# A change to a kernel

A Trainium2 kernel in raw Bass for eight cores. Each change is traced through the code before it is run; then its result is given, and at the end why.

## The inputs

From the reference program:

~~~python
kernel_name = 'mk_cond_resid_d4_seqx_r8_c6db6d'
~~~

The reference program's inputs, by name, type and shape, before any split over the cores:

~~~text
x: float32 [8, 128, 512]
itok_B_1_7: int32 [8]
itok_Bx16_0_63: int32 [8, 16]
itok_B_207_1644: int32 [8]
itok_B_0_2: int32 [8]
pos_BxS: int32 [8, 128]
itok_B_0_7: int32 [8]
mask_BxS_bf1: bool [8, 128]
L0_cond_weight: float32 [512, 512]
L0_cond_bias: float32 [512]
L0_cond_lora_a_weights: float32 [8, 16, 512]
L0_cond_lora_b_weights: float32 [8, 512, 16]
L0_cond_scaling_factors: float32 [8]
L1_cond_Wq: float32 [4096, 512]
L1_cond_Wk: float32 [1024, 512]
L1_cond_Wv: float32 [1024, 512]
L1_cond_Wo: float32 [512, 4096]
L1_cond_q_norm_w: float32 [128]
L1_cond_k_norm_w: float32 [128]
L1_cond_k_cache: float32 [64, 32, 8, 128]
L1_cond_v_cache: float32 [64, 32, 8, 128]
L2_cond_W: float32 [512, 512]
L2_cond_lora_A: float32 [5, 512, 32]
L2_cond_lora_B_w: float32 [512, 32]
L3_cond_wq: float32 [512, 4096]
L3_cond_wk: float32 [512, 1024]
L3_cond_wv: float32 [512, 1024]
L3_cond_wo: float32 [4096, 512]
L3_cond_aq: float32 [8, 512, 16]
L3_cond_bq: float32 [8, 16, 4096]
L3_cond_ak: float32 [8, 512, 16]
L3_cond_bk: float32 [8, 16, 1024]
L3_cond_av: float32 [8, 512, 16]
L3_cond_bv: float32 [8, 16, 1024]
L3_cond_ao: float32 [8, 4096, 16]
L3_cond_bo: float32 [8, 16, 512]
~~~

## The kernel

This version passes the check below. Parts that the changes do not touch are left out, as marked.

~~~python
from contextlib import ExitStack
import numpy as np
import concourse.bass as bass
from concourse import mybir
F32 = mybir.dt.float32
F32R = mybir.dt.float32r
I32 = mybir.dt.int32
U8 = mybir.dt.uint8
ALU = mybir.AluOpType
ACT = mybir.ActivationFunctionType
NCORES = 8
B, S, DM = 8, 128, 512
P = 128
CH = DM // P
HD = 128
HALF = HD // 2
G, HG = 8, 4
QW = HG * HD
KVW = 2 * HD
PW = QW + KVW
PAGES, PSIZE, NPP = 64, 32, 16
CACHE = NPP * PSIZE
CC = CACHE // P
KEYS = CACHE + S
KH = KEYS // 2
NCH = CC + 1
GPG = 2
ADAPTERS0, ADAPTERS2, ADAPTERS3 = 8, 5, 8
RANK0, RANK2, RANK3 = 16, 32, 16
OW = DM + RANK3
OH = OW // 2
BLOCK = 32
STACK = 3 * BLOCK
# ... lines 34 to 40 left out
PI_1 = 6.28125
PI_2 = round((TWO_PI - PI_1) * 2.0**21) / 2.0**21
PI_3 = TWO_PI - PI_1 - PI_2
SIN_MAX = 3.1415925
# ... lines 45 to 50 stand in the diff
class Pair:
    def __init__(self, hi, lo):
        self.hi, self.lo = hi, lo
    def __getitem__(self, key):
        return Pair(self.hi[key], self.lo[key])
class AttentionSems:
    def __init__(self, sem, layer):
        self.q_done = sem(layer + "_q_done")
        self.kv_done = sem(layer + "_kv_done")
        self.q_sb = sem(layer + "_q_sb")
        self.kv_sb = sem(layer + "_kv_sb")
        self.v_hi = sem(layer + "_v_hi")
# ... lines 63 to 99 left out
class DenseSems:
    def __init__(self, sem, layer):
        self.a_in = sem(layer + "_a_in")
        self.a_hi = sem(layer + "_a_hi")
        self.a_split = sem(layer + "_a_split")
        self.b_in = sem(layer + "_b_in")
        self.low_done = sem(layer + "_low_done")
        self.low_sb = sem(layer + "_low_sb")
        self.sum_done = sem(layer + "_sum_done")
        self.x_added = sem(layer + "_x_added")
def build(nc, d, out):
    with ExitStack() as ctx:
# ... lines 112 to 117 left out
        def sem(name):
            return ctx.enter_context(nc.semaphore(name))
        x = sb("x", [P, DM])
        xT = pair("xT", [P, CH, S])
        xT_f = sb("xT_f", [P, CH, S])
        w_in_st = sb("w_in_st", [P, IN_SLOTS, PW])
        w_in = pair("w_in", [P, 2, CH, PW])
        w_out = sb("w_out", [P, OUT_GROUPS, HG, OW])
        kv_st = sb("kv_st", [P, 2, CC, GPG * KVW])
        v = pair("v", [P, 2, NCH, HD])
        kT = pair("kT", [P, KEYS])
        qT = pair("qT", [P, QW])
# ... lines 130 to 140 left out
        mask1 = sb("mask1", [P, KEYS])
# ... lines 142 to 149 left out
        freqs = sb("freqs", [P, 2, HALF])
        ang = probs[:, 0, 0:2 * HALF]
        turns, part = (probs[:, 1, i * 4 * HALF:(i + 1) * 4 * HALF].rearrange("p (k e) -> p k e", k=2) for i in range(2))
        args = probs[:, 3, 0:4 * HALF].rearrange("p (k e) -> p k e", k=2)
        sines = sb("sines", [P, 2, 2, HALF])
        norm_w = sb("norm_w", [P, 4, HALF])
        norm_n = sb("norm_n", [P, 2, HALF])
        key_i = probs[:, 2, 0:CACHE].bitcast(I32)
        key_f = rope_b[:, 0:CACHE]
# ... lines 159 to 161 left out
        a0 = sb("a0", [P, CH * RANK0])
        a2_st = sb("a2_st", [P, CH * RANK2])
        a2 = pair("a2", [P, CH * RANK2])
        a3_st = sb("a3_st", [P, CH * 3 * RANK3])
        a3 = pair("a3", [P, CH, 2 * BLOCK])
        b_dense = sb("b_dense", [RANK2, DM + 1])
        lora_scale = b_dense[0:RANK0, DM:DM + 1]
# ... lines 169 to 171 left out
        b3 = sb("b3", [STACK, 2, PW], F32R)
# ... lines 173 to 179 left out
        tp0, tp1, pq, po = ps("tp0"), ps("tp1"), ps("pq"), ps("po")
        sc = [ps("sc0", 1024), ps("sc1", 1024)]
        kcT_ps, qT_ps, kT_ps1, kT_ps3 = (sc[1][:, 512:1024], sc[1][:, 0:QW], sc[0][:, 512:512 + S],
                                         tp1[:, KVW:KVW + S])
        pkv = tp1[:, 0:KVW]
        o_ps1, o_ps3 = pq[:], sc[1][:, 512:1024]
        po2 = sc[0][:, 512:512 + OH]
        pT_ps = [tp0[:], tp1[:], sc[0][:, 0:512], tp0[:], tp1[:]]
        dense_ps = sc[0][:, 0:DM]
        low3_ps = tp0[0:2 * BLOCK, 0:S]
        flipped = [bank[:, 0:2 * S].rearrange("p (c s) -> p c s", c=2) for bank in (tp0, tp1)]
# ... lines 191 to 196 stand in the diff
        kv_in = [sem("kv_in0"), sem("kv_in1")]
        b3_placed = [sem("b3_placed0"), sem("b3_placed1")]
        b3_in, b3_zeroed, b3_hi_made, b3_split = (sem(n) for n in ("b3_in", "b3_zeroed", "b3_hi_made", "b3_split"))
        a3_in, ao_in, bo_in = (sem(n) for n in ("a3_in", "ao_in", "bo_in"))
# ... lines 201 to 204 left out
        norms_made, a3_zeroed, a3_hi, a3_split = (sem(n) for n in (
            "norms_made", "a3_zeroed", "a3_hi", "a3_split"))
# ... lines 207 to 210 left out
            "final_low", "final_t", "final_sb", "final_sum", "x_final", "out_stored"))
        D0, A1, D2, A3 = DenseSems(sem, "d0"), CachedSems(sem, "a1"), DenseSems(sem, "d2"), AdaptedSems(sem, "a3")
        def out_arrived(m, h):
            return w_out_arrived[m % OUT_GROUPS][h], 16 * (m // OUT_GROUPS + 1)
# ... lines 215 to 222 stand in the diff
            else:
                A, g = (A1, n - WQKV1_AT) if n < W2_AT else (A3, n - WQKV3_AT)
                eng.wait_ge(A.q_done, g + 1)
                eng.wait_ge(A.kv_done, g + 1)
        def split_count(n):
            return n - FIRST_SPLIT + 1
        def wait_in_free(eng, n):
            if n - 2 >= FIRST_SPLIT:
                wait_multiplied(eng, n - 2)
        def in_hi(eng, copy, n, c):
            slot, arrived = in_slot(n, c)
            wait_in_free(eng, n)
            eng.wait_ge(w_in_arrived[slot], arrived)
            w = in_width(n)
            copy(w_in.hi[:, n % 2, c, 0:w], w_in_st[:, slot, 0:w]).then_inc(w_in_hi[c], 1)
        def in_lo(eng, ops, n, c):
            slot, _ = in_slot(n, c)
            eng.wait_ge(w_in_hi[c], split_count(n))
            w = in_width(n)
            ops.tensor_tensor(w_in.lo[:, n % 2, c, 0:w], w_in_st[:, slot, 0:w],
                              w_in.hi[:, n % 2, c, 0:w].bitcast(F32), ALU.subtract)\
               .then_inc(w_in_split[c], 1)
        def wait_out_free(eng, m, h):
            used = m - OUT_GROUPS
            if used >= 0:
                A, g = (A1, used) if used < G else (A3, used - G)
                eng.wait_ge(A.out_done, HG * g + h + 1)
        def three(outp, left, right, start, stop):
            nc.tensor.matmul(outp, left.hi, right.hi, start=start, stop=False)
            nc.tensor.matmul(outp, left.hi, right.lo, start=False, stop=False)
            return nc.tensor.matmul(outp, left.lo, right.hi, start=False, stop=stop)
        def normalise(ops, first, end):
            p = probs[:, first:end, :]
            r = recip[:, first:end].rearrange("p (h o) -> p h o", o=1).to_broadcast([P, end - first, KEYS])
            return ops.tensor_tensor(p, p, r, ALU.mult)
        def o_of(g):
            return roped[:, 0:QW] if g == G - 1 else oT[:]
        def kv_of(g, at, width):
            lo = (g % GPG) * KVW + at
            return kv_st[:, (g // GPG) % 2, :, lo:lo + width]
        def kv_arrived(g):
            return kv_in[(g // GPG) % 2], 16 * CC * (g // GPG // 2 + 1)
        block = ctx.enter_context(nc.Block())
# ... lines 266 to 275 stand in the diff
                    if used >= FIRST_SPLIT:
                        sp.wait_ge(w_in_split[c], split_count(used))
# ... lines 278 to 283 stand in the diff
            def place_b3(g):
                if g >= 2:
                    sp.wait_ge(A3.q_done, g - 1)
                    sp.wait_ge(A3.kv_done, g - 1)
                for i, part in enumerate((b3_lo, b3_hi, b3_hi)):
                    for below, lo, hi in ((0, 0, QW + HD), (RANK3, QW + HD, PW)):
                        at = i * BLOCK + below
# ... lines 291 to 306 stand in the diff
                    sp.wait_ge(b3_split, 1)
                    sp.wait_ge(b3_zeroed, 1)
                    place_b3(0)
                    place_b3(1)
                load_in(WQKV1_AT + g + 4)
                load_out(g + 1)
            load_in(WQKV3_AT + 3)
            for g in range(G - 1):
                if g + 2 < G:
                    place_b3(g + 2)
                if g + 4 < G:
                    load_in(WQKV3_AT + g + 4)
                load_out(G + g + 1)
            for half in range(2):
                at = slice(half * DM // 2, (half + 1) * DM // 2)
                sp.wait_ge(x_final, half + 1)
                sp.dma_start(out[:, at], x[:, at]).then_inc(out_stored, 16)
            sp.wait_ge(out_stored, 32)
        @block.tensor
        def _(pe):
# ... lines 327 to 330 left out
            def keep_warm(n):
                transposes([(po[:, 0:P], ident[:])] * n)
# ... lines 333 to 336 left out
                    transposes([(flipped[half][:, i], x[:, (2 * half + i) * P:(2 * half + i + 1) * P])
                                for i in range(2)]).then_inc(t_done, 1)
            def low_rank(bank, a, cols, last_of):
# ... lines 340 to 353 stand in the diff
            def weigh(bank, n, lo, hi, stop, flips=None, between=None):
                for c in range(CH):
                    if flips is not None:
                        pe.wait_ge(t_hi, 2 * (flips - 2) - 1 + c // 2)
                    pe.wait_ge(w_in_split[c], split_count(n))
                    w = w_in[:, n % 2, c, lo:hi]
                    nc.tensor.matmul(bank, xT.hi[:, c], w.hi, start=(c == 0), stop=False)
                    nc.tensor.matmul(bank, xT.hi[:, c], w.lo, start=False, stop=False)
                if flips is not None:
                    pe.wait_ge(t_lo, 2 * (flips - 2))
                if between is not None:
                    between()
                for c in range(CH):
                    last = nc.tensor.matmul(bank, xT.lo[:, c], w_in.hi[:, n % 2, c, lo:hi],
                                            start=False, stop=stop and c == CH - 1)
                return last
            def dense0():
                def low_ranks():
                    pe.wait_ge(D0.a_in, 16)
                    for c in range(CH):
                        last = nc.tensor.matmul(tp1[0:RANK0, 0:S], a0[:, c * RANK0:(c + 1) * RANK0], xT_f[:, c],
                                                start=(c == 0), stop=(c == CH - 1))
                    last.then_inc(D0.low_done, 1)
                weigh_whole(dense_ps, W0_AT, 0, DM, False, 1, low_ranks)
                pe.wait_ge(D0.b_in, 16)
                pe.wait_ge(bias_in, 16)
                pe.wait_ge(half_made, 1)
                pe.wait_ge(D0.low_sb, 1)
                nc.tensor.matmul(dense_ps, low[0:RANK0 + 1], b_dense[0:RANK0 + 1, 0:DM], start=False, stop=True)\
                    .then_inc(D0.sum_done, 1)
                keep_warm(4)
                flip_x(D0.x_added)
                keep_warm(5)
            def dense2():
# ... lines 388 to 390 left out
                weigh(dense_ps, W2_AT, 0, DM, False, 3, low_ranks)
                pe.wait_ge(D2.b_in, 16)
                pe.wait_ge(D2.low_sb, 1)
                nc.tensor.matmul(dense_ps, low[0:RANK2], b_dense[0:RANK2, 0:DM], start=False, stop=True)\
                    .then_inc(D2.sum_done, 1)
                flip_x(D2.x_added)
                keep_warm(5)
            def attention(A, cached):
                first_in, first_out = (WQKV1_AT, 0) if cached else (WQKV3_AT, G)
                o_ps, kT_ps = (o_ps1, kT_ps1) if cached else (o_ps3, kT_ps3)
# ... lines 401 to 404 left out
                        .then_inc(A.kc_t, 1)
                def project_kv(g):
                    n = first_in + g
# ... lines 408 to 413 stand in the diff
                    if not cached:
                        if g == 0:
                            pe.wait_ge(low3_hi, 5)
                            pe.wait_ge(low3_lo, 2)
# ... lines 418 to 429 stand in the diff
                    if not cached:
                        if g == 0:
                            pe.wait_ge(low3_hi, 3)
                            pe.wait_ge(low3_lo, 1)
                        pe.wait_ge(b3_placed[g % 2], B3_PLACED * (g // 2 + 1))
                        last = nc.tensor.matmul(pq[:], low3[:, 0], b3[:, g % 2, 0:QW], start=False, stop=True)
                    last.then_inc(A.q_done, 1)
                def low_ranks3():
                    pe.wait_ge(a3_split, 2)
                    for c in range(CH):
                        last = three(low3_ps, a3[:, c], xT[:, c], c == 0, c == CH - 1)
                    last.then_inc(low3_done, 1)
                def flip_q(g):
                    pe.wait_ge(A.roped_done, 2 if cached and g == 0 else 2 * g + 1)
                    transposes([(qT_ps[:, h * P:(h + 1) * P], roped[:, h * HD:(h + 1) * HD])
                                for h in range(HG)]).then_inc(A.qk_t, 1)
                def flip_k(g):
                    pe.wait_ge(A.roped_done, 2 * g + 2)
                    if not cached:
                        pe.wait_ge(A.v_hi, g + 1)
                    transposes([(kT_ps, roped[:, QW:QW + HD])]).then_inc(A.qk_t, 1)
                def scores(g, heads):
                    for h in heads:
                        q = qT[:, h * HD:(h + 1) * HD]
                        if cached:
                            if h >= 2:
                                pe.wait_ge(A.masked, HG * g + h - 1)
                            for i, (ql, kr) in enumerate(((q.hi, kT.hi), (q.hi, kT.lo), (q.lo, kT.hi))):
# ... lines 458 to 465 left out
                    if not cached:
                        last.then_inc(A.score_done, 1)
                def project_out(g, heads):
                    banks = ((po[:], 0, DM),) if cached else ((po[:, 0:OH], 0, OH), (po2, OH, OW))
                    m = first_out + g
                    pe.wait_ge(A.o_sb, g + 1)
                    if not cached:
                        pe.wait_ge(A.ao_sb, g + 1)
                    for h in heads:
                        pe.wait_ge(*out_arrived(m, h))
                        for bank, lo, hi in banks:
                            last = nc.tensor.matmul(bank, o_of(g)[:, h * HD:(h + 1) * HD], w_out[:, m % OUT_GROUPS, h, lo:hi],
# ... lines 478 to 484 left out
                def times_v(g, c, chunks):
                    if c == 0:
                        if cached and g > 0:
                            pe.wait_ge(A.q_sb, min(g + 2, G))
                            pe.wait_ge(A.rope_a, min(g + 3, G + 1))
                        if cached:
                            pe.wait_ge(A.vc_lo, g + 1)
                        pe.wait_ge(A.v_lo, g + 1)
                    pe.wait_ge(A.p_lo, chunks * g + c + 1)
                    three(po[:] if cached and g == 0 else o_ps, v[:, g % 2, c if cached else CC], pT[:, c % 3], c == 0, c == chunks - 1)\
                        .then_inc(A.pv_done, 1)
                def step1(g):
                    last = g == G - 1
                    if g == 1:
                        pe.wait_ge(x1_hi, 1)
                        pe.wait_ge(x1_lo, 1)
# ... lines 501 to 511 stand in the diff
                        project_out(g - 1, [0, 1, 2])
                    pe.wait_ge(A.scaled, 2 * g + (1 if last else 2))
                    if last:
# ... lines 515 to 517 left out
                    if not last:
                        pe.wait_ge(A.kv_sb, g + 2)
                        pe.wait_ge(A.v_hi, g + 2)
# ... lines 521 to 537 left out
                def step3(g):
# ... lines 539 to 541 left out
                    if not last:
                        project_q(g + 1)
# ... lines 544 to 546 left out
                    if not last:
                        project_kv(g + 1)
# ... lines 549 to 559 left out
                    times_v(g, 0, 1)
                    if last:
                        project_out(g - 1, [3])
                    if g == 0:
# ... lines 564 to 587 stand in the diff
            dense2()
            attention(A3, False)
            pe.wait_ge(final_low, 1)
            nc.tensor.matmul(tp0[0:RANK3, 0:S], o_low[:], ident[:], start=True, stop=True,
# ... lines 592 to 594 left out
            for half in range(2):
                at = slice(half * DM // 2, (half + 1) * DM // 2)
                nc.tensor.matmul((tp1, pq)[half][:, 0:DM // 2], o_lowT, b_dense[0:RANK3, at], start=True, stop=True)\
                    .then_inc(final_sum, 1)
        @block.scalar
        def _(act):
            def copy(o, i, **kw):
                return nc.scalar.activation(o, i, ACT.Copy, **kw)
            def flip_whole(n):
                for half in range(2):
                    act.wait_ge(t_done, 2 * n - 1 + half)
                    copy(xT_f[:, 2 * half:2 * half + 2], flipped[half]).then_inc(t_f, 1)
            def flip_hi(n):
                for half in range(2):
                    act.wait_ge(t_done, 2 * n - 1 + half)
                    copy(xT.hi[:, 2 * half:2 * half + 2], flipped[half]).then_inc(t_hi, 1)
            def low_of(D, rank, scale):
                act.wait_ge(D.low_done, 1)
                act.wait_ge(half_made, 1)
                copy(low[0:rank], tp1[0:rank, 0:S], scale=scale).then_inc(D.low_sb, 1)
            def take_kv(A, g):
# ... lines 616 to 618 left out
                copy(qkv[:, QW:PW], pkv).then_inc(A.kv_sb, 1)
                copy(v.hi[:, g % 2, CC, :], pkv[:, HD:KVW]).then_inc(A.v_hi, 1)
            def take_q(A, g):
                act.wait_ge(A.q_done, g + 1)
                copy(qkv[:, 0:QW], pq[:]).then_inc(A.q_sb, 1)
            def keys_hi(g):
                act.wait_ge(A1.kc_t, g + 1)
                copy(kT.hi[:, 0:CACHE], kcT_ps).then_inc(A1.kc_hi, 1)
            def values_hi(g):
                act.wait_ge(*kv_arrived(g))
                copy(v.hi[:, g % 2, 0:CC, :], kv_of(g, HD, HD)).then_inc(A1.vc_hi, 1)
            def take_flipped_q(A, g, q):
                act.wait_ge(A.qk_t, 2 * g + 1)
                copy(q, qT_ps).then_inc(A.qk_hi, 1)
            def take_flipped_k(A, g, k, kT_ps):
                act.wait_ge(A.qk_t, 2 * g + 2)
                copy(k, kT_ps).then_inc(A.qk_hi, 1)
# ... lines 636 to 640 left out
            def p_hi(A, g, c, chunks):
                act.wait_ge(A.p_t, chunks * g + c + 1)
                copy(pT.hi[:, c % 3, :], pT_ps[c]).then_inc(A.p_hi, 1)
            def scale_heads(g, heads):
                for h in heads:
                    if h % 2 == 0:
                        act.wait_ge(A1.recip_done, 2 * g + h // 2 + 1)
                    copy(probs[:, h, :], probs[:, h, :], scale=recip[:, h:h + 1]).then_inc(A1.scaled, 1)
            def step1(g):
                last = g == G - 1
                between = g > 0 and not last
                if between:
                    in_hi(act, copy, g + 3, 3)
                exp(A1, g, 0, KEYS)
                exp(A1, g, 1, KEYS)
# ... lines 656 to 662 stand in the diff
                exp(A1, g, 3, KEYS)
                if g == 0:
                    scale_heads(g, range(2))
                if last:
                    scale_heads(g, [2])
# ... lines 668 to 682 stand in the diff
                    split_b3()
                if not last:
                    take_flipped_k(A1, g + 1, kT.hi[:, CACHE:KEYS], kT_ps1)
                if g + 2 < G:
                    in_hi(act, copy, g + 4, 2)
                act.wait_ge(A1.pv_done, NCH * g + NCH)
                copy(o_of(g), po[:] if g == 0 else o_ps1).then_inc(A1.o_sb, 1)
            def split_b3():
                act.wait_ge(b3_in, 16)
                copy(b3_all.hi, b3_st).then_inc(b3_hi_made, 1)
            def step3(g):
# ... lines 694 to 696 left out
                if 0 < g < G - 2:
                    for c in range(2):
                        in_hi(act, copy, WQKV3_AT + g + 2, c)
                if not last:
                    take_q(A3, g + 1)
# ... lines 702 to 707 left out
                if not last:
                    take_flipped_q(A3, g + 1, qT3[:])
                    take_flipped_k(A3, g + 1, kT3[:], kT_ps3)
                if g + 3 < G:
                    in_hi(act, copy, WQKV3_AT + g + 3, 2)
# ... lines 713 to 738 stand in the diff
                in_hi(act, copy, WQKV3_AT, c)
            flip_hi(3)
            low_of(D2, RANK2, LORA_SCALING2)
            flip_hi(4)
            for c in range(2):
                in_hi(act, copy, WQKV3_AT + 1, c)
            act.wait_ge(low3_done, 1)
            copy(low3_hi_q_kv[:], low3_ps).then_inc(low3_hi, 1)
            act.wait_ge(low3_hi, 1)
            for m in range(2):
                hi = low3_hi_q_kv[m * BLOCK:(m + 1) * BLOCK].bitcast(F32)
                for part in range(2):
                    copy(low3[part * BLOCK:(part + 1) * BLOCK, m], hi).then_inc(low3_hi, 1)
            take_q(A3, 0)
            take_kv(A3, 0)
            for c in range(2, CH):
                in_hi(act, copy, WQKV3_AT + 2, c)
            take_flipped_q(A3, 0, qT3[:])
            take_flipped_k(A3, 0, kT3[:], kT_ps3)
            for c in range(2):
                in_hi(act, copy, WQKV3_AT + 2, c)
# ... lines 760 to 762 left out
            copy(o_lowT, tp0[0:RANK3, 0:S]).then_inc(final_sb, 1)
        @block.vector
        def _(dve):
# ... lines 766 to 771 left out
            def lo_part(dst, src, hi_sem, value, lo_sem):
                dve.wait_ge(hi_sem, value)
                vec.tensor_tensor(dst.lo, src, dst.hi.bitcast(F32), ALU.subtract).then_inc(lo_sem, 1)
# ... lines 775 to 777 left out
            def split_a(D, st, dst):
                dve.wait_ge(D.a_in, 16)
                vec.tensor_copy(dst.hi[:], st[:]).then_inc(D.a_hi, 1)
                lo_part(dst[:], st[:], D.a_hi, 1, D.a_split)
            def add_to_x(bank, added):
                for half in range(2):
                    at = slice(half * DM // 2, (half + 1) * DM // 2)
                    vec.tensor_tensor(x[:, at], x[:, at], bank[:, at], ALU.add).then_inc(added, 1)
            def add_sum(D):
                dve.wait_ge(D.sum_done, 1)
                add_to_x(dense_ps, D.x_added)
# ... lines 789 to 796 left out
            def turns_of_angles():
# ... lines 798 to 800 left out
                dve.wait_ge(const_in, 16)
# ... lines 802 to 832 left out
            def cache_mask():
                vec.tensor_scalar(mask1[:, 0:CACHE], key_f, small_f[:, N_ROWS:N_ROWS + 1], MASKED1,
# ... lines 835 to 838 left out
            def keys_lo(g):
                lo_part(kT[:, 0:CACHE], kcT_ps, A1.kc_hi, g + 1, A1.kc_lo)
            def q_lo(g):
                lo_part(qT[:], qT_ps, A1.qk_hi, 2 * g + 1, A1.qk_lo)
            def k_lo(g):
                lo_part(kT[:, CACHE:KEYS], kT_ps1, A1.qk_hi, 2 * g + 2, A1.qk_lo)
            def p_lo(A, g, c, chunks):
                lo_part(pT[:, c % 3, :], pT_ps[c], A.p_hi, chunks * g + c + 1, A.p_lo)
            def product(dst, src, at, table, lo, hi, n, whole=qkv):
                view = lambda t, a: t[:, at:at + n * HD].rearrange("p (h e) -> p h e", e=HD)[:, :, a:a + hi - lo]
                return vec.tensor_tensor(view(dst, lo), view(whole, src),
                                         table[:, :, lo:hi].to_broadcast([P, n, hi - lo]), ALU.mult)
            def norm_sums(g, heads=range(HG + 1)):
                dve.wait_ge(A1.q_sb, g + 1)
                for h in heads:
                    if h == HG:
                        dve.wait_ge(A1.kv_sb, g + 1)
                    head = qkv[:, h * HD:(h + 1) * HD]
                    again = head if h == HG else pq[:, h * HD:(h + 1) * HD]
# ... lines 858 to 865 left out
            def rope_k0():
                dve.wait_ge(A1.kv_sb, 1)
                norm_sum0(HG, qT3[:, 0:HD])
                product(rope_a, 0, QW, cos_k, 0, HD, 1).then_inc(A1.rope_a, 1)
                dve.wait_ge(A1.rope_a, 1)
                dve.wait_ge(A1.rope_b, 1)
                vec.tensor_tensor(roped[:, QW:QW + HD], rope_a[:, QW:QW + HD], rope_b[:, QW:QW + HD], ALU.add)\
                   .then_inc(A1.k_added, 1)
            def rope_q0():
                dve.wait_ge(A1.q_sb, 1)
                product(rope_a, 0, 0, cos_q, 0, HD, HG)
                product(rope_b, 0, 0, sin_q, HALF, HD, HG).then_inc(A1.rope_a, 1)
# ... lines 878 to 883 stand in the diff
                dve.wait_ge(A1.summed, (HG + 1) * (g + 1))
                product(rope_a, 0, 0, cos_q, 0, HD, HG, pq)
                product(rope_a, 0, QW, cos_k, 0, HD, 1).then_inc(A1.rope_a, 1)
# ... lines 887 to 890 left out
            def rope3(g, between=None):
                dve.wait_ge(A3.q_sb, g + 1)
                product(rope_a, 0, 0, cos_3, 0, HD, HG, pq)
                product(rope_b, 0, 0, sin_3, HALF, HD, HG, pq).then_inc(A3.rope_a, 1)
                dve.wait_ge(A3.rope_a, 2 * g + 1)
                dve.wait_ge(A3.rope_b, 2 * g + 1)
                vec.tensor_tensor(roped[:, 0:QW], rope_a[:, 0:QW], rope_b[:, 0:QW], ALU.add)\
                   .then_inc(A3.roped_done, 1)
                if between is not None:
                    between()
                dve.wait_ge(A3.kv_sb, g + 1)
                product(rope_a, 0, QW, cos_3, 0, HD, 1).then_inc(A3.rope_a, 1)
                dve.wait_ge(A3.rope_a, 2 * g + 2)
                dve.wait_ge(A3.rope_b, 2 * g + 2)
                vec.tensor_tensor(roped[:, QW:QW + HD], rope_a[:, QW:QW + HD], rope_b[:, QW:QW + HD], ALU.add)\
# ... lines 906 to 912 left out
                    accum_out=neg_max[:, h:h + 1]).then_inc(A1.masked, 1)
            def step1(g):
                last = g == G - 1
# ... lines 916 to 931 stand in the diff
                normalise(vec, 3 if last else 2, HG).then_inc(A1.norm_done, 1)
                if g == 0:
                    norm_sums(g + 1, range(2))
                    for c in range(2):
# ... lines 936 to 942 left out
                for c in range(2 if g == 0 else 0, NCH):
                    p_lo(A1, g, c, NCH)
                    if c == 4 and not last:
                        q_lo(g + 1)
                    if not last and c == 2:
# ... lines 948 to 955 stand in the diff
                for h in range(HG):
                    vec.tensor_tensor_reduce(
                        out=probs[:, h, 0:S], in0=sc[0][:, h * S:(h + 1) * S], in1=mask3[:], scale=-SCALE,
                        scalar=FMAX, op0=ALU.add, op1=ALU.min, accum_out=neg_max[:, h:h + 1])\
                       .then_inc(A3.masked, 1)
                if g == 0:
                    in_lo(dve, vec, WQKV3_AT + 2, 2)
# ... lines 963 to 966 left out
                vec.tensor_tensor(p, p, recip[:].rearrange("p (h o) -> p h o", o=1).to_broadcast([P, HG, S]),
                                  ALU.mult).then_inc(A3.norm_done, 1)
                if g == 0:
                    rope3(g + 1, lambda: p_lo(A3, g, 0, 1))
                    in_lo(dve, vec, WQKV3_AT + 2, 3)
                elif not last:
                    rope3(g + 1)
                if 0 < g < G - 2:
                    in_lo(dve, vec, WQKV3_AT + g + 2, 2)
                if g > 0:
                    p_lo(A3, g, 0, 1)
                if 0 < g < G - 2:
                    in_lo(dve, vec, WQKV3_AT + g + 2, 3)
            row_numbers()
            turns_of_angles()
            key_numbers()
            for i in range(3):
                less_turns(i)
# ... lines 985 to 995 stand in the diff
            dve.wait_ge(x1_hi, 1)
            vec.tensor_tensor(xT.lo[:], xT_f[:], xT.hi[:].bitcast(F32), ALU.subtract).then_inc(x1_lo, 1)
            token_mask()
# ... lines 999 to 1004 left out
            for c in range(2, CH):
                in_lo(dve, vec, WQKV3_AT, c)
            dve.wait_ge(mask3_made, 2)
            vec.tensor_scalar(mask3[:], mask3[:], -1.0, FMAX, ALU.add, ALU.mult).then_inc(mask3_made, 1)
            add_sum(D2)
            flip_lo(4)
            for c in range(2, CH):
                in_hi(dve, vec.tensor_copy, WQKV3_AT + 1, c)
# ... lines 1013 to 1020 left out
            for c in range(2, CH):
                in_lo(dve, vec, WQKV3_AT + 1, c)
# ... lines 1023 to 1025 left out
            vec.tensor_copy(o_low[:], po2[:, DM - OH:OH]).then_inc(final_low, 1)
            vec.tensor_tensor(x[:, 0:OH], x[:, 0:OH], po[:, 0:OH], ALU.add)
            link(vec.tensor_tensor(x[:, OH:DM], x[:, OH:DM], po2[:, 0:DM - OH], ALU.add))
            for half in range(2):
                at = slice(half * DM // 2, (half + 1) * DM // 2)
                dve.wait_ge(final_sum, half + 1)
                vec.tensor_tensor(x[:, at], x[:, at], (tp1, pq)[half][:, 0:DM // 2], ALU.add).then_inc(x_final, 1)
        @block.gpsimd
        def _(pool):
            gp = nc.gpsimd
            def gather(dst, table, column, parts=P):
                return gp.indirect_dma_start(
                    dst, None, table, bass.IndirectOffsetOnAxis(rows[0:parts, column:column + 1], 0))
            def gather_kv(t, chunks=range(CC)):
                for c in chunks:
                    gather(kv_st[:, t % 2, c], d["kv"], ROW_KV + t * CC + c).then_inc(kv_in[t % 2], 16)
            def sines1():
# ... lines 1043 to 1045 left out
                for t_sin, k in ((sin_q, 0), (sin_k, 1)):
                    gp.tensor_tensor(t_sin[:, 0, 0:HALF], sin1, norm_n[:, k], ALU.mult)
                    ins = gp.tensor_tensor(t_sin[:, 0, HALF:HD], sin1, norm_w[:, 2 * k], ALU.mult)
                ins.then_inc(tables_made, 1)
            def tables3():
# ... lines 1051 to 1054 left out
                gp.tensor_copy(sin_3[:, 0, HALF:HD], sin3).then_inc(tables_made, 1)
            def split_values(g):
                pool.wait_ge(A1.vc_hi, g + 1)
                dst = v[:, g % 2, 0:CC, :]
                gp.tensor_tensor(dst.lo, kv_of(g, HD, HD), dst.hi.bitcast(F32), ALU.subtract).then_inc(A1.vc_lo, 1)
            def split_v(A, g):
                pool.wait_ge(A.v_hi, g + 1)
                dst = v[:, g % 2, CC, :]
                gp.tensor_tensor(dst.lo, qkv[:, QW + HD:PW], dst.hi.bitcast(F32), ALU.subtract).then_inc(A.v_lo, 1)
            def rope_part(at, n, sin, lo, hi):
                src = qkv[:, at:at + n * HD].rearrange("p (h e) -> p h e", e=HD)
# ... lines 1066 to 1068 left out
            def rope0():
                pool.wait_ge(A1.kv_sb, 1)
                rope_part(QW, 1, sin_k, 0, HALF)
                rope_part(QW, 1, sin_k, HALF, HD).then_inc(A1.rope_b, 1)
# ... lines 1073 to 1077 left out
                gp.tensor_tensor(roped[:, QW:QW + HD], roped[:, QW:QW + HD],
                                 rstd[:, 0, HG:HG + 1].to_broadcast([P, HD]), ALU.mult).then_inc(A1.roped_done, 1)
                pool.wait_ge(A1.q_sb, 1)
                rope_part(0, HG, sin_q, 0, HALF).then_inc(A1.rope_b, 1)
                pool.wait_ge(A1.summed, HG + 1)
                gp.tensor_tensor(rstd[:, 0, 0:HG], sumsq[:, 0:HG], neg_half[:, 0:HG], ALU.pow).then_inc(A1.scale_done, 1)
            def rope1(g):
                pool.wait_ge(A1.q_sb, g + 1)
                for at, n, sin in ((0, HG, sin_q), (QW, 1, sin_k)):
                    if n == 1:
                        pool.wait_ge(A1.kv_sb, g + 1)
                    rope_part(at, n, sin, 0, HALF)
                    rope_part(at, n, sin, HALF, HD).then_inc(A1.rope_b, 1)
                pool.wait_ge(A1.summed, (HG + 1) * (g + 1))
                gp.tensor_tensor(rstd[:, g % 2, :], sumsq[:], neg_half[:], ALU.pow).then_inc(A1.scale_done, 1)
                if g > 1:
                    pool.wait_ge(A1.rope_b, 2 * g + 2)
                    pool.wait_ge(A1.rope_a, g + 2)
                    gp.tensor_tensor(roped[:], rope_a[:], rope_b[:], ALU.add).then_inc(A1.roped_done, 1)
                pool.wait_ge(A1.scale_done, g + 1)
                pool.wait_ge(A1.roped_done, 2 * g + 1)
                gp.tensor_tensor(roped[:, QW:QW + HD], roped[:, QW:QW + HD],
                                 rstd[:, g % 2, HG:HG + 1].to_broadcast([P, HD]), ALU.mult).then_inc(A1.roped_done, 1)
            def rope3(g):
                pool.wait_ge(A3.q_sb, g + 1)
                rope_part(0, HG, sin_3, 0, HALF).then_inc(A3.rope_b, 1)
                pool.wait_ge(A3.kv_sb, g + 1)
                rope_part(QW, 1, sin_3, 0, HALF)
                rope_part(QW, 1, sin_3, HALF, HD).then_inc(A3.rope_b, 1)
            def step1(g):
                last = g == G - 1
                if last:
                    pool.wait_ge(A1.recip_done, 2 * g + 1)
                    normalise(gp, 0, 2).then_inc(A1.pool_scaled, 1)
# ... lines 1112 to 1114 left out
                if not last:
                    for c in range(2):
                        in_lo(pool, gp, g + 3, c)
# ... lines 1118 to 1124 left out
                if g == G - 2:
                    pool.wait_ge(A1.kc_t, G)
                    pool.wait_ge(A1.vc_lo, G)
                    gather(b3_st, d["b3"], ROW_A3).then_inc(b3_in, 16)
            def split_b3():
                pool.wait_ge(b3_hi_made, 1)
                gp.tensor_tensor(b3_all.lo, b3_st, b3_hi, ALU.subtract).then_inc(b3_split, 1)
            def place_ao(g):
                used = g - OUT_GROUPS
                if used >= 0:
                    pool.wait_ge(A3.out_done, HG * (used + 1))
                gp.tensor_copy(w_out[:, (G + g) % OUT_GROUPS, :, DM:OW],
                               ao_st[:, g].rearrange("p (h r) -> p h r", r=RANK3)).then_inc(A3.ao_sb, 1)
            def step3(g):
                last = g == G - 1
                if 0 < g < G - 2:
                    in_lo(pool, gp, WQKV3_AT + g + 2, 0)
# ... lines 1142 to 1146 left out
                if 0 < g < G - 2:
                    in_lo(pool, gp, WQKV3_AT + g + 2, 1)
            def split_a3():
                pool.wait_ge(a3_in, 16)
                pool.wait_ge(a3_zeroed, 2)
                src = a3_st[:].rearrange("p (c k) -> p c k", c=CH)
                places = ((slice(0, RANK3), slice(0, RANK3)), (slice(BLOCK, 2 * BLOCK), slice(RANK3, 3 * RANK3)))
                for to, at in places:
                    gp.tensor_copy(a3.hi[:, :, to], src[:, :, at]).then_inc(a3_hi, 1)
                pool.wait_ge(a3_hi, 2)
                for to, at in places:
                    gp.tensor_tensor(a3.lo[:, :, to], src[:, :, at], a3.hi[:, :, to].bitcast(F32), ALU.subtract)\
                      .then_inc(a3_split, 1)
            gp.memset(ident[:], 0.0).then_inc(ident_made, 1)
            pool.wait_ge(ident_made, 1)
            gp.affine_select(out=ident[:], in_=ident[:], compare_op=ALU.not_equal, fill=1.0, base=0,
                             pattern=[[-1, P]], channel_multiplier=1).then_inc(ident_made, 1)
            gp.memset(low[:], 1.0)
            gp.memset(neg_half[:], -0.5).then_inc(half_made, 1)
            gp.memset(mask1[:, CACHE:KEYS], 0.0).then_inc(masks_made, 1)
            pool.wait_ge(half_made, 1)
            gp.iota(key_i, pattern=[[1, CACHE]], base=0, channel_multiplier=0).then_inc(keys_made, 1)
# ... lines 1169 to 1178 stand in the diff
            rope0()
            split_v(A1, 0)
            split_values(0)
# ... lines 1182 to 1187 stand in the diff
                if g == 5:
                    gather(ao_st[:].rearrange("p g w -> p (g w)"), d["ao3"], ROW_A3).then_inc(ao_in, 16)
                    tables3()
                    pool.wait_ge(mask3_made, 1)
                    gp.affine_select(out=mask3[:], in_=mask3[:], compare_op=ALU.is_ge, fill=0.0, base=0,
# ... lines 1193 to 1198 left out
            for c in range(2):
                in_lo(pool, gp, WQKV3_AT, c)
            pool.wait_ge(D2.sum_done, 1)
            gather(b_dense[0:RANK3, 0:DM], d["bo3"], ROW_BO3, RANK3).then_inc(bo_in, 16)
            for c in range(2):
                in_lo(pool, gp, WQKV3_AT + 1, c)
# ... lines 1205 to 1207 left out
            for c in range(2):
                in_lo(pool, gp, WQKV3_AT + 2, c)
            for g in range(G):
                step3(g)
def kernel(**inputs):
# ... lines 1213 to 1216 left out
    def w_rows(w):
        return w.reshape(CH, P, -1).transpose(1, 0, 2)
    def qkv_groups(wq, wk, wv):
        parts = [w.reshape(CH, P, G, -1).transpose(2, 1, 0, 3) for w in (wq, wk, wv)]
        return np.concatenate(parts, axis=3)
    def o_groups(w):
        return w.reshape(G, HG, HD, DM).transpose(0, 2, 1, 3)
    def a_tables(t):
        return t.reshape(t.shape[0], CH, P, -1).transpose(0, 2, 1, 3).reshape(t.shape[0] * P, -1)
    half = np.arange(HALF, dtype=np.float32)
    freqs = np.stack([
        np.float32(1.0) / np.float32(10000.0) ** (np.float32(2) * half / np.float32(HD)),
        np.float32(500000.0) ** (-half / np.float32(HALF))]).astype(np.float32)
    lane = np.arange(P)
    fixed = np.zeros((P, 2 * N_ROWS + 1), np.float32)
    for column, stride, offset in ((ROW_A0, P, lane), (ROW_B0, RANK0, lane % RANK0),
# ... lines 1233 to 1241 left out
    b3 = [a[k].reshape(ADAPTERS3, RANK3, G, -1).transpose(0, 2, 1, 3)
# ... lines 1243 to 1289 left out
~~~

## The check

Each version is built for the chip and then run in the instruction-level simulator with its race detector on. The run must end, and the outputs must be finite and agree with the reference within bounds. A version can fail by a data race, a semaphore race, a deadlock, NaN or inf, wrong values, a read of memory that it has not written, or a refusal by the build. The simulator fills memory that was never written with NaN and refuses most reads of bytes that still belong to an earlier tile.

## Change 1, to the kernel above

~~~diff
--- before.py
+++ after.py
@@ -45,6 +45,7 @@
 ROUND = 1.5 * 2.0**23
 W0_AT, WQKV1_AT, W2_AT, WQKV3_AT = 0, 1, 1 + G, 2 + G
 IN_SLOTS, OUT_GROUPS = 8, 3
+W0_HOME = OUT_GROUPS - 1
 FIRST_SPLIT = WQKV1_AT + 2
 ROW_A0, ROW_B0, ROW_A2, ROW_A3, ROW_BO3, ROW_KV = range(6)
 N_ROWS = ROW_KV + CC * G // GPG
@@ -191,6 +192,7 @@
         small_in, fixed_in, x_in, const_in, attn_in = (sem(n) for n in (
             "small_in", "fixed_in", "x_in", "const_in", "attn_in"))
         bias_in, norms_in = sem("bias_in"), sem("norms_in")
+        w0_in = [sem(f"w0_in{c}") for c in range(CH)]
         w_in_arrived = [sem(f"w_in_arrived{i}") for i in range(IN_SLOTS)]
         w_out_arrived = [[sem(f"w_out_arrived{i}_{h}") for h in range(HG)] for i in range(OUT_GROUPS)]
         w_in_hi, w_in_split = ([sem(f"{n}{c}") for c in range(CH)] for n in ("w_in_hi", "w_in_split"))
@@ -215,8 +217,13 @@
         def in_width(n):
             return DM if n in (W0_AT, W2_AT) else PW
         def in_slot(n, c):
-            k = n * CH + c
+            k = (n - WQKV1_AT) * CH + c
             return k % IN_SLOTS, 16 * (k // IN_SLOTS + 1)
+        def whole(n, c, lo, hi):
+            if n == W0_AT:
+                return w_out[:, W0_HOME, c, lo:hi], w0_in[c], 16
+            slot, arrived = in_slot(n, c)
+            return w_in_st[:, slot, lo:hi], w_in_arrived[slot], arrived
         def wait_multiplied(eng, n):
             if n in (W0_AT, W2_AT):
                 eng.wait_ge((D0 if n == W0_AT else D2).sum_done, 1)
@@ -266,10 +273,10 @@
         @block.sync
         def _(sp):
             def load_in(n):
-                src = (d["w0"] if n == W0_AT else d["w2"] if n == W2_AT else
+                src = (d["w2"] if n == W2_AT else
                        d["wqkv1"][n - WQKV1_AT] if n < W2_AT else d["wqkv3"][n - WQKV3_AT])
                 used = n - IN_SLOTS // CH
-                if 0 <= used < FIRST_SPLIT:
+                if WQKV1_AT <= used < FIRST_SPLIT:
                     wait_multiplied(sp, used)
                 for c in range(CH):
                     slot, _ = in_slot(n, c)
@@ -278,6 +285,8 @@
                     sp.dma_start(w_in_st[:, slot, 0:in_width(n)], src[:, c]).then_inc(w_in_arrived[slot], 16)
             def load_out(m):
                 src = d["wo1"][m] if m < G else d["wo3"][m - G]
+                if m == W0_HOME:
+                    sp.wait_ge(D0.sum_done, 1)
                 for h in range(HG):
                     wait_out_free(sp, m, h)
                     sp.dma_start(w_out[:, m % OUT_GROUPS, h, 0:DM], src[:, h]).then_inc(out_arrived(m, h)[0], 16)
@@ -291,16 +300,19 @@
                         sp.dma_start(b3[at:at + RANK3, g % 2, lo:hi].bitcast(F32),
                                      part[g * RANK3:(g + 1) * RANK3, lo:hi]).then_inc(b3_placed[g % 2], 16)
             sp.dma_start(small[:], d["small"]).then_inc(small_in, 16)
-            load_in(W0_AT)
+            sp.dma_start(freqs[:], d["freqs"].to_broadcast([P, 2, HALF])).then_inc(const_in, 16)
+            for c in range(CH):
+                sp.dma_start(w_out[:, W0_HOME, c, 0:DM], d["w0"][:, c]).then_inc(w0_in[c], 16)
             sp.dma_start(b_dense[RANK0:RANK0 + 1, 0:DM], d["bias"]).then_inc(bias_in, 16)
             sp.dma_start(norm_w[:], d["norms"].to_broadcast([P, 4, HALF])).then_inc(norms_in, 16)
-            sp.wait_ge(D0.a_in, 16)
+            sp.wait_ge(a3_zeroed, 1)
             load_in(WQKV1_AT)
             load_in(WQKV1_AT + 1)
+            load_in(WQKV1_AT + 2)
+            load_out(0)
+            sp.wait_ge(D0.sum_done, 1)
             sp.dma_start(b_dense[0:RANK2, 0:DM], d["b2"]).then_inc(D2.b_in, 16)
             sp.dma_start(attn_u8[:], d["attn"].to_broadcast([P, S])).then_inc(attn_in, 16)
-            load_out(0)
-            load_in(WQKV1_AT + 2)
             load_in(WQKV1_AT + 3)
             for g in range(G):
                 if g == G - 1:
@@ -340,14 +352,13 @@
                 for c in range(CH):
                     last = three(bank, a[:, cols(c)], xT[:, c], c == 0, c == CH - 1)
                 last.then_inc(last_of, 1)
-            def weigh_whole(bank, n, lo, hi, stop, flips=None, between=None):
-                for c in range(CH):
-                    slot, arrived = in_slot(n, c)
+            def weigh_whole(bank, n, lo, hi, stop, flips=None, between=None, chunks=range(CH)):
+                for c in chunks:
+                    w, arrived, value = whole(n, c, lo, hi)
                     if flips is not None:
                         pe.wait_ge(t_f, 2 * flips - 1 + c // 2)
-                    pe.wait_ge(w_in_arrived[slot], arrived)
-                    last = nc.tensor.matmul(bank, xT_f[:, c], w_in_st[:, slot, lo:hi], start=(c == 0),
-                                            stop=stop and c == CH - 1)
+                    pe.wait_ge(arrived, value)
+                    last = nc.tensor.matmul(bank, xT_f[:, c], w, start=(c == 0), stop=stop and c == CH - 1)
                     if c == CH - 2 and between is not None:
                         between()
                 return last
@@ -408,6 +419,9 @@
                     if n < FIRST_SPLIT:
                         if g == 0:
                             pe.wait_ge(t_f, 4)
+                        else:
+                            pe.wait_ge(A.kv_sb, g)
+                            pe.wait_ge(A.v_hi, g)
                         last = weigh_whole(pkv, n, QW, PW, True)
                     else:
                         last = weigh(pkv, n, QW, PW, cached)
@@ -418,12 +432,16 @@
                         pe.wait_ge(b3_placed[g % 2], B3_PLACED * (g // 2 + 1))
                         last = nc.tensor.matmul(pkv, low3[:, 1], b3[:, g % 2, QW:PW], start=False, stop=True)
                     last.then_inc(A.kv_done, 1)
-                def project_q(g):
+                def project_q(g, chunks=range(CH)):
                     if cached and g >= 2:
                         pe.wait_ge(A.o_sb, g - 1)
                     n = first_in + g
                     if n < FIRST_SPLIT:
-                        last = weigh_whole(pq[:], n, 0, QW, True)
+                        if g > 0:
+                            pe.wait_ge(A.q_sb, g)
+                        last = weigh_whole(pq[:], n, 0, QW, True, chunks=chunks)
+                        if CH - 1 not in chunks:
+                            return
                     else:
                         last = weigh(pq[:], n, 0, QW, cached, 4 if n == WQKV3_AT else None,
                                      low_ranks3 if n == WQKV3_AT else None)
@@ -501,11 +519,12 @@
                     pe.wait_ge(A.qk_lo, 2 * g + 2)
                     pe.wait_ge(A.kc_lo, g + 1)
                     scores(g, [0, 1])
-                    if not last:
+                    if 0 < g and not last:
                         project_kv(g + 1)
                     scores(g, [2, 3])
+                    if 0 < g and not last:
+                        project_q(g + 1)
                     if not last:
-                        project_q(g + 1)
                         pe.wait_ge(A.masked, HG * g + HG)
                         flip_cached(g + 1)
                     if g >= 1:
@@ -564,24 +583,28 @@
                         flip_k(g + 1)
                 if cached:
                     project_kv(0)
+                    project_q(0)
                     flip_cached(0)
-                    project_q(0)
-                    keep_warm(16)
+                    project_kv(1)
+                    project_q(1, range(CH // 2))
                 else:
                     project_q(0)
                     project_kv(0)
                     keep_warm(6)
                 flip_q(0)
                 flip_k(0)
-                keep_warm(12 if cached else 4)
+                if cached:
+                    project_q(1, range(CH // 2, CH))
+                else:
+                    keep_warm(4)
                 for g in range(G):
                     (step1 if cached else step3)(g)
                 project_out(G - 1, range(HG))
             pe.wait_ge(ident_made, 2)
-            keep_warm(14)
+            keep_warm(36)
             pe.wait_ge(x_in, 16)
             flip_x(None)
-            keep_warm(24)
+            keep_warm(5)
             dense0()
             attention(A1, True)
             flip_x(A1.x_added)
@@ -656,7 +679,7 @@
                 if not last:
                     take_kv(A1, g + 1)
                 if g == 0:
-                    in_hi(act, copy, g + 3, 3)
+                    in_hi(act, copy, g + 3, 2)
                 if 0 < g and not last:
                     scale_heads(g, range(2))
                 exp(A1, g, 2, KEYS)
@@ -668,15 +691,15 @@
                 if not last:
                     take_q(A1, g + 1)
                     keys_hi(g + 1)
-                if between:
+                if not last:
                     in_hi(act, copy, g + 3, 0)
                     in_hi(act, copy, g + 3, 1)
                 for c in range(NCH):
                     p_hi(A1, g, c, NCH)
                     if c == 4 and not last:
                         take_flipped_q(A1, g + 1, qT.hi[:])
-                    if g == 0 and c in (1, 3):
-                        in_hi(act, copy, g + 3, c // 2)
+                    if g == 0 and c == 1:
+                        in_hi(act, copy, g + 3, 3)
                     if c == 2 and not last:
                         values_hi(g + 1)
                 if last:
@@ -713,26 +736,24 @@
                     in_hi(act, copy, WQKV3_AT + g + 3, 3)
                 act.wait_ge(A3.pv_done, g + 1)
                 copy(o_of(g), o_ps3).then_inc(A3.o_sb, 1)
+            act.dma_start(x[:], d["x"]).then_inc(x_in, 16)
             act.dma_start(fixed[:], d["fixed"]).then_inc(fixed_in, 16)
-            act.dma_start(x[:], d["x"]).then_inc(x_in, 16)
-            act.dma_start(freqs[:], d["freqs"].to_broadcast([P, 2, HALF])).then_inc(const_in, 16)
             flip_whole(1)
+            act.wait_ge(D0.b_in, 16)
+            low_of(D0, RANK0, lora_scale)
             act.wait_ge(args_made, 1)
             nc.scalar.activation(sines[:].rearrange("p k l e -> p k (l e)"), args, ACT.Sin).then_inc(sines_made, 1)
             act.wait_ge(half_made, 1)
             nc.scalar.activation(warm[:], neg_half[:, 0:1], ACT.Exp)
-            act.wait_ge(D0.b_in, 16)
-            low_of(D0, RANK0, lora_scale)
             flip_whole(2)
             take_kv(A1, 0)
+            take_q(A1, 0)
             keys_hi(0)
+            values_hi(0)
+            take_flipped_q(A1, 0, qT.hi[:])
+            take_flipped_k(A1, 0, kT.hi[:, CACHE:KEYS], kT_ps1)
             act.wait_ge(t_f, 4)
             copy(xT.hi[:], xT_f[:]).then_inc(x1_hi, 1)
-            values_hi(0)
-            take_q(A1, 0)
-            take_flipped_q(A1, 0, qT.hi[:])
-            take_flipped_k(A1, 0, kT.hi[:, CACHE:KEYS], kT_ps1)
-            in_hi(act, copy, WQKV1_AT + 2, 2)
             for g in range(G):
                 step1(g)
             for c in range(CH):
@@ -878,6 +899,7 @@
                 dve.wait_ge(A1.rope_a, 2)
                 dve.wait_ge(A1.rope_b, 2)
                 vec.tensor_tensor(roped[:, 0:QW], rope_a[:, 0:QW], rope_b[:, 0:QW], ALU.add).then_inc(A1.roped_done, 1)
+                keys_lo(0)
                 for h in range(HG):
                     norm_sum0(h, oT[:, h * HD:(h + 1) * HD])
             def rope1(g):
@@ -916,16 +938,12 @@
                 dve.wait_ge(A1.scale_done, g + 1)
                 least1(g, 0)
                 least1(g, 1)
-                if g == 0:
-                    in_lo(dve, vec, g + 3, 2)
                 dve.wait_ge(A1.exp_done, HG * g + 2)
                 vec.reciprocal(recip[:, 0:2], denom[:, 0:2]).then_inc(A1.recip_done, 1)
                 least1(g, 2)
                 least1(g, 3)
-                if 0 < g and not last:
+                if not last:
                     in_lo(dve, vec, g + 3, 2)
-                if g == 0:
-                    in_lo(dve, vec, g + 3, 3)
                 dve.wait_ge(A1.exp_done, HG * g + HG)
                 vec.reciprocal(recip[:, 2:HG], denom[:, 2:HG]).then_inc(A1.recip_done, 1)
                 dve.wait_ge(A1.recip_done, 2 * g + 2)
@@ -948,8 +966,7 @@
                         keys_lo(g + 1)
                 if not last:
                     k_lo(g + 1)
-                    if g > 0:
-                        in_lo(dve, vec, g + 3, 3)
+                    in_lo(dve, vec, g + 3, 3)
             def step3(g):
                 last = g == G - 1
                 dve.wait_ge(A3.score_done, g + 1)
@@ -985,11 +1002,10 @@
             sine_arguments()
             cache_mask()
             norm_weights()
+            add_sum(D0)
             tables()
             dve.wait_ge(cosines_made, 1)
-            add_sum(D0)
             rope_k0()
-            keys_lo(0)
             rope_q0()
             q_lo(0)
             k_lo(0)
@@ -1169,10 +1185,9 @@
             pool.wait_ge(rows_made, 1)
             gather(a0[:], d["a0"], ROW_A0).then_inc(D0.a_in, 16)
             gather(b_dense[0:RANK0], d["b0"], ROW_B0, RANK0).then_inc(D0.b_in, 16)
+            gp.memset(a3.hi[:].bitcast(F32), 0.0).then_inc(a3_zeroed, 1)
             gather_kv(0)
-            for t in (a3.hi, a3.lo):
-                gp.memset(t[:].bitcast(F32), 0.0).then_inc(a3_zeroed, 1)
-            gp.memset(b3[:].bitcast(F32), 0.0).then_inc(b3_zeroed, 1)
+            gp.memset(a3.lo[:].bitcast(F32), 0.0).then_inc(a3_zeroed, 1)
             sines1()
             pool.wait_ge(tables_made, 1)
             pool.wait_ge(masks_made, 2)
@@ -1182,6 +1197,8 @@
             gather_kv(1)
             for g in range(G):
                 step1(g)
+                if g == 1:
+                    gp.memset(b3[:].bitcast(F32), 0.0).then_inc(b3_zeroed, 1)
                 if g == 4:
                     gather(a2_st[:], d["a2"], ROW_A2).then_inc(D2.a_in, 16)
                     gather(a3_st[:], d["a3"], ROW_A3).then_inc(a3_in, 16)
~~~

### Trace

1. Hunks in order.
- `W0_HOME = 2`; four semaphores `w0_in`; `in_slot` rebased to `WQKV1_AT`; `whole()` picks `w_out` group 2 for W0.
- `load_in`: guard is now `WQKV1_AT <= used < FIRST_SPLIT`. `load_out(2)` waits `D0.sum_done`.
- Sync queue: freqs moved here, W0 goes to `w_out`, wait on `a3_zeroed`, then loads 1, 2, 3, `load_out(0)`, `D0.sum_done`, b2, attn, load 4.
- `weigh_whole` and `project_q` take `chunks`; new waits `kv_sb`, `v_hi`, `q_sb`.
- `step1(0)` on PE drops `project_kv(1)` and `project_q(1)`, which move to the prologue (banks `tp1`, `pq`). Warm-up counts change.
- Scalar: `in_hi` order for n=3, `low_of(D0)` before Sin, prologue order.
- Vector: `keys_lo(0)` into `rope_q0`, `in_lo` places, `add_sum(D0)` before `tables()`.
- GpSimd: a3 memsets split around `gather_kv(0)`; b3 memset after `step1(1)`.

2. Input slots by hand. n=1: k=0..3, slots 0..3, value 16. n=2: slots 4..7, value 16. n=3: slots 0..3, value 32. n=4: slots 4..7, value 32. n=5: slots 0..3, value 48. `load_in(1)` has used=-1 and `load_in(2)` has used=0, so neither waits and both fill fresh slots. `load_in(3)` has used=1 and waits `q_done>=1`, `kv_done>=1`, so every read of slots 0..3 has finished. `load_in(4)` waits for 2 and 2. `load_in(5)` has used=3 and waits `w_in_split[c]>=1`, matching slot reuse. Can a wait for 16 on slot 4 meet a different load? The next increment comes only after `q_done>=2`, hence after PE's waits. The last load, n=13, follows the same chain at distance two.

3. W0 in `w_out[:, 2, c, 0:DM]`. `w_out` has HG=4 rows of OW=528 columns, so c=0..3 and 512 columns fit. PE waits `w0_in[c]>=16` before each chunk, one DMA per semaphore. The first overwrite is `load_out(2)`, in the loop at g=1, behind `sp.wait_ge(D0.sum_done, 1)`. The sum matmul follows the W0 matmuls, and MATMULs complete in program order by the Trainium skill's TensorE page. `load_out(0)` and `load_out(1)` touch groups 0 and 1. Both operands are plain F32 as before. Closed.

4. Does moving b2 expose `b_dense`? Formerly the W0 slot-reuse wait guarded it. Now an explicit `sp.wait_ge(D0.sum_done, 1)` stands before the b2 DMA, after the reads of `b_dense[0:17]` by the sum matmul. The scale column DM lies outside `0:DM`, and `low_of(D0)` also finished before `sum_done`.

5. Does the sync queue cycle? `load_in(3)` blocks on `q_done>=1`. That needs D0: x, fixed and small are issued, freqs, W0, bias and norms stand earlier on the queue, and a0 and b0 come from GpSimd. It then needs n=1 weights, already issued. `a3_zeroed>=1` comes from a memset right after the b0 gather. `load_in(4)` needs `q_done>=2`, which needs `project_q(1)` second half behind `flip_q(0)` and `flip_k(0)`, that is `roped_done>=2`. That needs tables, kv_sb, q_sb and the pool's `rope0`, none depending on load 4. attn is issued before load 4. No cycle.

6. Scalar prologue. `low_of(D0)` waits `b_in`, `low_done`, `half_made`; none waits on Sin. Vector runs `sine_arguments` before `add_sum(D0)`, so `args_made` arrives regardless. Vector then reaches `tables()` with Sin no longer behind anything of its own. `lora_scale` is read after `act.wait_ge(D0.b_in, 16)`. `flip_whole(2)` follows and feeds `t_f` 3 and 4.

7. PE prologue. `project_kv(0)` writes tp1 after `t_f>=4`; `project_q(0)` writes pq; `flip_cached(0)` writes sc1 upper. `project_kv(1)` rewrites tp1 after `kv_sb>=1` and `v_hi>=1`, both scalar reads of `pkv`. Other readers of tp1 here: `rope_k0` and the pool use `qkv`. The kv(1) result must survive until `take_kv(A1, 1)`; the probability transposes into tp1 come after `pe.wait_ge(A.kv_sb, g + 2)` and `v_hi`. Safe.

8. `project_q(1, range(2))`: waits `q_sb>=1`, start at c=0, returns before the increment because 3 is not in chunks. Flips go to sc1 lower and sc0 upper, other banks, so no start clears pq's bits. The second call covers c=2,3 with start False, stop at 3, then `q_done` becomes 2. Sums are complete.

9. Does anything else read pq for group 0? `rope_q0` uses `product` with its default `whole=qkv`, and `take_q` is covered by `q_sb`. `norm_sum0` is left out; `norm_sums` for later groups does read pq, so this one cannot be confirmed. Group 0's printed consumers all take `qkv`, and its caller passes only a head and a scratch area.

10. Does an earlier `q_done=2` let `take_q(A1, 1)` overwrite `qkv` early? It stands in scalar's `step1(0)` after the four exps, which need group 0's scores, hence `qk_lo>=2`. Vector's group 0 reads precede its `q_lo(0)`, and the pool's rope parts precede the `rope_b` value vector waited for. `take_kv(A1, 1)` stands after exps 0 and 1, with the same implication. The kc_lo implication also survives, since scores wait it.

11. `times_v(0)` goes to `po`, so pq holds q(1) until `norm_sums(1)` and `rope1(1)`. `project_q(2)` is still in `step1(1)`, and its waits there are unchanged. The drop of two projections from `step1(0)` leaves the `masked>=4` wait ahead of `flip_cached(1)`.

12. `keys_lo(0)` now follows the roped q add. It reads sc1 upper after `kc_hi>=1`; `flip_q(0)` writes sc1 lower, another bank. Scores overwrite sc1 only after `kc_lo>=1`. Scalar reaches `keys_hi(0)` after `take_q(0)`, which needs only `q_done=1`. No loop.

13. n=3 splitting. Scalar order: c=2 after `take_kv`, c=0 and 1 after `keys_hi(1)`, c=3 at chunk 1. Vector: `in_lo(3,2)` after `least1(3)`, whose `w_in_hi[2]` scalar supplies after exps 0 and 1 only. Vector has issued `least1` for all heads before that, so exps 2 and 3 cannot stall on it. `in_lo(3,3)` is at the end. All `w_in_hi` counts reach 1 before n=4's copies, and each chunk is split once. `x1_hi` is later, but weigh(3) in `step1(1)` waits `x1_hi` and `x1_lo`.

14. b3 memset is on the pool after `step1(1)`; the placements wait `b3_zeroed` at g=7. `split_a3` waits `a3_zeroed>=2`, and both increments are from one engine in order.

15. Weighed: no printed line breaks an order, a count or a sum. The riskiest new access is the early write of pq by `project_q(1)`, closed by `pe.wait_ge(A.q_sb, g)` for scalar and by the `qkv` source in `rope_q0` for vector; the unseen `norm_sum0` is the remaining doubt, and it would be a data race. The forecast is a pass.

Verdict before the run: it passes the check (chance of passing: 80 in 100).

### Result

The version passed the check. It also gave the right result on a Trainium2 chip.

## Why change 1 passed

A near version failed with a data race:

~~~text
RaceCondition: Single-core race (core 0)
WRITE(b_dense) without proper synchronization with prior op WRITE(b_dense) that updates bias_in to 16, but this WRITE only waited on bias_in >= 0. Both are SDMA packets (numbered per (queue, engine) ring, over the whole run, in the order their producers registered them): prior is packets on HWDGE queue of SP (qSPDynamicHW) engines 0 (#6 on engine 0); current is packets on HWDGE queue of SP (qSPDynamicHW) engines 0,1,2,3,4,5,6,7,8,9,10,11,12,13,14,15 (#16 on engine 0): the two DMAs spray these bytes over their engines differently (or the simulator does not know which engine moves which byte of  [cut]
[cut]
~~~

From that version to this one:

~~~diff
--- before.py
+++ after.py
@@ -309,8 +309,9 @@
             load_in(WQKV1_AT)
             load_in(WQKV1_AT + 1)
+            load_in(WQKV1_AT + 2)
+            load_out(0)
+            sp.wait_ge(D0.sum_done, 1)
             sp.dma_start(b_dense[0:RANK2, 0:DM], d["b2"]).then_inc(D2.b_in, 16)
             sp.dma_start(attn_u8[:], d["attn"].to_broadcast([P, S])).then_inc(attn_in, 16)
-            load_in(WQKV1_AT + 2)
-            load_out(0)
             load_in(WQKV1_AT + 3)
             for g in range(G):
~~~

The tensor at stake is `b_dense`, which the near version's message names. The b2 DMA writes `b_dense[0:RANK2, 0:DM]`, rows 0 to 31, which include row 16. The bias DMA writes that row, and dense0's last matmul reads rows 0 to 16.

In the passing kernel before, `load_in(WQKV1_AT + 1)` had used = 0. The guard `0 <= used < FIRST_SPLIT` made the queue wait for `D0.sum_done` ahead of b2. The new guard `WQKV1_AT <= used < FIRST_SPLIT` removes that wait.

The version keeps the order with `sp.wait_ge(D0.sum_done, 1)` just before b2. PE increments it on a matmul issued after its own `pe.wait_ge(bias_in, 16)`, so bias has landed and been read. `load_in(WQKV1_AT + 2)`, also ahead of b2 now, waits for `A1.q_done` and `A1.kv_done`, which come later on PE.

The near version had neither ahead of b2. Its message names two writes of `b_dense`, the prior one updating `bias_in`, the current one having waited on `bias_in >= 0`. That is bias against b2, on SP engine 0 and on engines 0 to 15. The deciding rule is the skill's DMA page: DMAs on one queue are not ordered in their writes, so a completion semaphore is needed.

The trace in hindsight. Step 4 decided it: it names the lost slot-reuse wait and the line that replaces it, though it speaks of the reads and leaves out the bias write in row 16. It also omits that `load_in(WQKV1_AT + 2)` gives a second order.

Step 2 is false at "The last load, n=13": the A3 loop runs `load_in(WQKV3_AT + g + 4)` up to g = 3, so the last is n = 17; the distance of two still holds.

Step 9 rests on the left-out body of `norm_sum0`; the pass settles that doubt about `pq`, in the simulator by its race detector. The chip run gave right values.

To carry over. When a buffer moves out of a slot ring, list every later DMA on that queue which relied on the ring's reuse wait, including writes to other tensors, and check that each still has a completion wait ahead of it.
